# A change to a kernel

A Trainium2 kernel in raw Bass for eight cores. Each change is traced through the code before it is run; then its result is given, and at the end why.

## The inputs

From the reference program:

~~~python
kernel_name = 'mk_seq_preln_d1_jaxref_1024_656095'
def setup_inputs(seed: int = 0):
    np.random.seed(seed)
    _w = jnp.asarray
    def _L0_attn_setup():
        import jax, jax.numpy as jnp
        import numpy as np
        B, S, D = (4, 2048, 1024)
        KD, VD = (1024, 1024)
        key = jax.random.key(seed)
        ks = jax.random.split(key, 9)
        sc_in = 1.0 / np.sqrt(D)
        sc_v = 1.0 / np.sqrt(VD)
        return {'x': jax.random.normal(ks[0], (B, S, D), dtype=jnp.float32), 'Wq': jax.random.normal(ks[1], (KD, D), dtype=jnp.float32) * sc_in, 'bq': jax.random.normal(ks[2], (KD,), dtype=jnp.float32) * 0.01, 'Wk': jax.random.normal(ks[3], (KD, D), dtype=jnp.float32) * sc_in, 'bk': jax.random.normal(ks[4], (KD,), dtype=jnp.float32) * 0.01, 'Wv': jax.random.normal(ks[5], (VD, D), dtype=jnp.float32) * sc_in, 'bv': jax.random.normal(ks[6], (VD,), dtype=jnp.float32) * 0.01, 'Wo': jax.random.normal(ks[7], (D, VD), dtype=jnp.float32) * sc_v, 'bo': jax.random.normal(ks[8], (D,), dtype=jnp.float32) * 0.01}
    _L0_attn_in = _L0_attn_setup()
    def _L0_ffn_setup():
        import jax, jax.numpy as jnp
        import numpy as np
        DIM = 1024
        def _reference_tuple_inner(x, W_r, W_k, W_v, mu_r, mu_k):
            B, T, C = x.shape
            x_prev = jnp.concatenate([jnp.zeros((B, 1, C), x.dtype), x[:, :-1, :]], axis=1)
            xr = mu_r * x + (1.0 - mu_r) * x_prev
            xk = mu_k * x + (1.0 - mu_k) * x_prev
            r = jax.nn.sigmoid(jnp.einsum('btc,dc->btd', xr, W_r))
            k = jnp.einsum('btc,dc->btd', xk, W_k)
            k_act = jnp.square(jax.nn.relu(k))
            out = r * jnp.einsum('btc,dc->btd', k_act, W_v)
            new_state = x[:, -1, :]
            return (out, new_state)
        key = jax.random.key(seed)
        ks = jax.random.split(key, 6)
        B, T, C = (8, 2048, DIM)
        x = jax.random.normal(ks[0], (B, T, C), dtype=jnp.float32)
        s = 1.0 / np.sqrt(C)
        W_r = jax.random.uniform(ks[1], (C, C), jnp.float32, -s, s)
        W_k = jax.random.uniform(ks[2], (C, C), jnp.float32, -s, s)
        W_v = jax.random.uniform(ks[3], (C, C), jnp.float32, -s, s)
        mu_r = jax.random.uniform(ks[4], (C,), jnp.float32)
        mu_k = jax.random.uniform(ks[5], (C,), jnp.float32)
        return {'x': x, 'W_r': W_r, 'W_k': W_k, 'W_v': W_v, 'mu_r': mu_r, 'mu_k': mu_k}
    _L0_ffn_in = _L0_ffn_setup()
    _d = {
        "L0_attn_x": _L0_attn_in["x"],
        "L0_attn_Wq": _L0_attn_in["Wq"],
        "L0_attn_bq": _L0_attn_in["bq"],
        "L0_attn_Wk": _L0_attn_in["Wk"],
        "L0_attn_bk": _L0_attn_in["bk"],
        "L0_attn_Wv": _L0_attn_in["Wv"],
        "L0_attn_bv": _L0_attn_in["bv"],
        "L0_attn_Wo": _L0_attn_in["Wo"],
        "L0_attn_bo": _L0_attn_in["bo"],
        "L0_ffn_W_r": _L0_ffn_in["W_r"],
        "L0_ffn_W_k": _L0_ffn_in["W_k"],
        "L0_ffn_W_v": _L0_ffn_in["W_v"],
        "L0_ffn_mu_r": _L0_ffn_in["mu_r"],
        "L0_ffn_mu_k": _L0_ffn_in["mu_k"],
    }
    _x0 = _d["L0_attn_x"]
    _d["L0_attn_x"] = jax.random.normal(jax.random.fold_in(jax.random.key(seed), 1), (8, 4096, 1024), dtype=_x0.dtype)
    del _x0
    return _d
~~~

## The kernel

This version passes the check below. Parts that the changes do not touch are left out, as marked.

~~~python
import numpy as np
import ml_dtypes
import concourse.bass as bass
import concourse.mybir as mybir
from concourse.bass_utils import run_bass_kernel_spmd
F32 = mybir.dt.float32
BF16 = mybir.dt.bfloat16
AF = mybir.ActivationFunctionType
OP = mybir.AluOpType
AX = mybir.AxisListType
D = 1024
NCH = 8
class Region:
    def __init__(self, nc, base, top):
        self.nc = nc
        self.cur = base
        self.top = top
    def t(self, name, shape, dtype):
        per_part = int(np.prod(shape[1:])) * mybir.dt.size(dtype)
        addr = (self.cur + 63) & ~63
        self.cur = addr + per_part
        assert self.cur <= self.top, (
            f"SBUF overflow: {name} ends at {self.cur} > {self.top}")
        return self.nc.alloc_sbuf_tensor_at(name, shape, dtype, offset=addr)
def build_core(S):
    nc = bass.Bass("TRN2", target_bir_lowering=False)
    NU = S // 512
    NBLK = S // 128
    QG = 1024
    NG = S // QG
    SUBS = QG // 128
    TUC = 256
    NU2 = S // TUC
    assert S % QG == 0
    xd = nc.dram_tensor("x", [S, D], F32, kind="ExternalInput")
    wd = {w: nc.dram_tensor(w + "t", [D, D], F32, kind="ExternalInput")
          for w in ("wq", "wk", "wv", "wo", "wr", "wk2", "wv2")}
    bqf = nc.dram_tensor("bqf", [128, 8], F32, kind="ExternalInput")
    bkf = nc.dram_tensor("bkf", [128, 8], F32, kind="ExternalInput")
    bof = nc.dram_tensor("bof", [128, 8], F32, kind="ExternalInput")
    murf = nc.dram_tensor("murf", [128, 8], F32, kind="ExternalInput")
    mukf = nc.dram_tensor("mukf", [128, 8], F32, kind="ExternalInput")
    bvbd = nc.dram_tensor("bvb", [128, D], F32, kind="ExternalInput")
    idbd = nc.dram_tensor("idb", [128, 128], BF16, kind="ExternalInput")
    idfd = nc.dram_tensor("idf", [128, 128], F32, kind="ExternalInput")
    maskd = nc.dram_tensor("mask", [128, 128], F32, kind="ExternalInput")
    epsd = nc.dram_tensor("epsc", [128, 1], F32, kind="ExternalInput")
    yd = nc.dram_tensor("y", [S, D], F32, kind="ExternalOutput")
    sqh = nc.dram_tensor("sqh", [NCH, 128, S], BF16, kind="Internal")
    sql = nc.dram_tensor("sql", [NCH, 128, S], BF16, kind="Internal")
    skh = nc.dram_tensor("skh", [NCH, 128, S], BF16, kind="Internal")
    skl = nc.dram_tensor("skl", [NCH, 128, S], BF16, kind="Internal")
    svh = nc.dram_tensor("svh", [NBLK, 128, D], BF16, kind="Internal")
    svl = nc.dram_tensor("svl", [NBLK, 128, D], BF16, kind="Internal")
    sx1 = nc.dram_tensor("sx1", [NBLK, 128, D], F32, kind="Internal")
    xr3 = xd.ap().rearrange("(n p) m -> n p m", p=128)
    yr3 = yd.ap().rearrange("(n p) m -> n p m", p=128)
    ps_a = nc.alloc_psum_tensor("ps_a", [128, 512], F32)
    ps_b = nc.alloc_psum_tensor("ps_b", [128, 512], F32)
    ps_c = nc.alloc_psum_tensor("ps_c", [128, 1024], F32)
    ps_d = nc.alloc_psum_tensor("ps_d", [128, 1024], F32)
    ps_t1 = nc.alloc_psum_tensor("ps_t1", [128, 1024], BF16)
    ps_t2 = nc.alloc_psum_tensor("ps_t2", [128, 1024], BF16)
# ... lines 64 to 68 left out
    c_idb = nc.alloc_sbuf_tensor("c_idb", [128, 128], BF16)
    c_idf = nc.alloc_sbuf_tensor("c_idf", [128, 128], F32)
    c_mask = nc.alloc_sbuf_tensor("c_mask", [128, 128], F32)
    c_bq = nc.alloc_sbuf_tensor("c_bq", [128, 8], F32)
    c_bk = nc.alloc_sbuf_tensor("c_bk", [128, 8], F32)
    c_bo = nc.alloc_sbuf_tensor("c_bo", [128, 8], F32)
    c_mur = nc.alloc_sbuf_tensor("c_mur", [128, 8], F32)
    c_muk = nc.alloc_sbuf_tensor("c_muk", [128, 8], F32)
    c_bv = nc.alloc_sbuf_tensor("c_bv", [128, D], F32)
    c_eps = nc.alloc_sbuf_tensor("c_eps", [128, 1], F32)
# ... lines 79 to 81 left out
    NCONST = 16 * len(consts)
# ... lines 83 to 126 left out
    a_sb = [rb.t(f"a_sb{i}", [128, 512], F32) for i in range(4)]
    p_sb = [rb.t(f"p_sb{i}", [128, 512], F32) for i in range(2)]
    phi = [rb.t(f"phi{i}", [128, 512], BF16) for i in range(2)]
    plo = [rb.t(f"plo{i}", [128, 512], BF16) for i in range(2)]
    phiT = [rb.t(f"phiT{i}", [128, 512], BF16) for i in range(2)]
    ploT = [rb.t(f"ploT{i}", [128, 512], BF16) for i in range(2)]
# ... lines 133 to 205 left out
    b_p = sem_of("b_p")
    b_phi = sem_of("b_phi")
    b_plo = sem_of("b_plo")
    b_t1 = sem_of("b_t1")
    b_t2 = sem_of("b_t2")
    b_e1 = sem_of("b_e1")
    b_e2 = sem_of("b_e2")
# ... lines 213 to 252 left out
    items = []
    first_item = []
    for g in range(NG):
        first_item.append(len(items))
        for j in range(2 * (g + 1)):
            for s in range(max(0, 4 * j - 8 * g), SUBS):
                qi = g * SUBS + s
                n_k = min(512, (qi + 1) * 128 - j * 512)
                diag = (qi + 1) * 128 - j * 512 <= 512
                items.append((g, j, s, n_k, j == 0, diag))
    first_item.append(len(items))
    chunks = [(g, j) for g in range(NG) for j in range(2 * (g + 1))]
    chunk_no = {gj: n for n, gj in enumerate(chunks)}
# ... lines 266 to 270 left out
    def wsl(t, ki, mo):
        return t.ap()[:, ki * 1024 + mo * 128: ki * 1024 + (mo + 1) * 128]
    def half(t, ki, h):
        return t.ap()[:, ki * 1024 + h * 512: ki * 1024 + (h + 1) * 512]
    def ysl(t, ki):
        return t.ap()[:, ki * 512:(ki + 1) * 512]
    def ysl256(t, ki):
        return t.ap()[:, ki * 256:(ki + 1) * 256]
    def c512(t, k):
        return t.ap()[:, k * 512:(k + 1) * 512]
    def c1024(t, k):
        return t.ap()[:, k * 1024:(k + 1) * 1024]
    wA_names = ("wq", "wk", "wv")
    wC_names = ("wr", "wk2", "wv2")
    def w_rows(name, ki):
        return wd[name].ap().rearrange("(c p) m -> c p m", p=128)[ki]
    YSPLIT = 640
# ... lines 288 to 290 left out
        def load_x(u):
            if u >= 2:
                e.wait_ge(a_tp, 8 * (u - 1))
            for b in range(4):
                e.dma_start(out=c1024(xa[u % 2], b),
                            in_=xr3[u * 4 + b]).then_inc(x_ld[u % 2], 16)
# ... lines 297 to 312 left out
        def load_q(g):
            if g > 0:
                e.wait_ge(o_t, 16 * g)
            for c in range(NCH):
                e.dma_start(out=c1024(qhiT, c),
                            in_=sqh.ap()[c][:, g * QG:(g + 1) * QG]
                            ).then_inc(q_ld, 16)
                e.dma_start(out=c1024(qloT, c),
                            in_=sql.ap()[c][:, g * QG:(g + 1) * QG]
                            ).then_inc(q_ld, 16)
# ... lines 323 to 362 left out
        def load_w(n):
            if n >= 2:
                e.wait_ge(wc_hi, n - 1)
                e.wait_ge(wc_lo, n - 1)
            e.dma_start(out=stgD[n % 2].ap(),
                        in_=w_rows(wC_names[n // 8], n % 8)
                        ).then_inc(wc_ld[n % 2], 16)
        def load_x1(u):
            if u >= 1:
                e.wait_ge(f_y, u)
            for b in range(2):
                e.dma_start(out=c1024(xin, b), in_=sx1.ap()[u * 2 + b]
                            ).then_inc(xin_ld, 16)
            if u >= 2:
                e.wait_ge(y_st[u % 2], 32 * (u // 2))
            for b in range(2):
                e.dma_start(out=c1024(x1c[u % 2], b), in_=sx1.ap()[u * 2 + b]
                            ).then_inc(x1_ld[u % 2], 16)
# ... lines 381 to 390 left out
    def mm24(e, out, w_hi, w_lo, x_hi, x_lo, wf, xf):
        for k in range(NCH):
            e.matmul(out, wf(w_hi, k), xf(x_hi, k), start=(k == 0),
                     stop=False)
            e.matmul(out, wf(w_hi, k), xf(x_lo, k), start=False, stop=False)
            m = e.matmul(out, wf(w_lo, k), xf(x_hi, k), start=False,
                         stop=(k == NCH - 1))
        return m
    def tensor_prog(e):
# ... lines 400 to 450 left out
        def qk(i):
            g, j, s, n_k, first, diag = items[i]
            n = chunk_no[(g, j)]
            li = i - first_item[g]
            if li == 0:
                e.wait_ge(q_ld, 256 * (g + 1))
# ... lines 457 to 462 left out
            else:
                e.wait_ge(a_qkf, 16 * NU)
            out = psS[li % 2].ap()[:, 0:n_k]
            for k in range(NCH):
                qh = qhiT.ap()[:, k * 1024 + s * 128:k * 1024 + (s + 1) * 128]
                ql = qloT.ap()[:, k * 1024 + s * 128:k * 1024 + (s + 1) * 128]
                kh = khiT[n % 2].ap()[:, k * 512:k * 512 + n_k]
                kl = kloT[n % 2].ap()[:, k * 512:k * 512 + n_k]
                e.matmul(out, qh, kh, start=(k == 0), stop=False)
                e.matmul(out, qh, kl, start=False, stop=False)
                m = e.matmul(out, ql, kh, start=False, stop=(k == NCH - 1))
            m.then_inc(b_qk, 1)
        def rest(i):
            g, j, s, n_k, first, diag = items[i]
            n = chunk_no[(g, j)]
            li = i - first_item[g]
            p = li % 2
            nkb = n_k // 128
            e.wait_ge(b_phi, i + 1)
            if li > 0:
                e.wait_ge(b_e1, i)
            elif g > 0:
                e.wait_ge(o_te, 16 * g)
            for kb in range(nkb):
                m = e.transpose(psT[0].ap()[:, kb * 128:(kb + 1) * 128],
                                phi[p].ap()[:, kb * 128:(kb + 1) * 128],
                                c_idb.ap())
            m.then_inc(b_t1, 1)
            e.wait_ge(b_plo, i + 1)
            if li > 0:
                e.wait_ge(b_e2, i)
            for kb in range(nkb):
                m = e.transpose(psT[1].ap()[:, kb * 128:(kb + 1) * 128],
                                plo[p].ap()[:, kb * 128:(kb + 1) * 128],
                                c_idb.ap())
            m.then_inc(b_t2, 1)
            e.wait_ge(b_e1, i + 1)
            e.wait_ge(b_e2, i + 1)
# ... lines 501 to 518 left out
        for g in range(NG):
            i0, i1 = first_item[g], first_item[g + 1]
            for i in range(i0, i0 + 3):
                qk(i)
# ... lines 523 to 568 left out
            if c == 0:
                e.wait_ge(f_y, u + 1)
            t = nt[0]
            nt[0] += 1
            if t >= 2:
                tp_free(t - 2)
            else:
                e.wait_ge(o_e4, 16 * NG)
            for b in range(2):
                m = e.transpose(
                    psS[t % 2].ap()[:, b * 128:(b + 1) * 128],
                    y2c[u % 2].ap()[:, b * 1024 + c * 128:
                                    b * 1024 + (c + 1) * 128], c_idf.ap())
            m.then_inc(f_tp, 1)
        def tp_free(t):
            kind, n = tp_kind[t]
            e.wait_ge(f_ev if kind == "y" else f_x1, n + 1)
        def hfree(n):
            if n < 4:
                e.wait_ge(o_at, 16 * NG)
                return
            u, k = divmod(n - 4, 24)
            done = (f_sig, f_relu, f_of)[k // 8]
            e.wait_ge(done, 8 * u + k % 8 + 1)
        for c in range(NCH):
            chunk(0, c)
        for u in range(NU2):
            p = u % 2
            fi = 0
            for st in range(3):
                if u == 0:
                    e.wait_ge(wc_hi, 8 * (st + 1))
                    e.wait_ge(wc_lo, 8 * (st + 1))
                for mo in range(NCH):
                    n = 24 * u + 8 * st + mo
                    hfree(n)
                    out = psH[n % 4][:, 0:256]
                    x_hi = (xr_hi[p], xk_hi[p], k2_hi)[st]
                    x_lo = (xr_lo[p], xk_lo[p], k2_lo)[st]
                    for k in range(NCH):
                        if mo == 0 and st == 0:
                            e.wait_ge(f_hi, 16 * u + 2 * k + 2)
                            e.wait_ge(f_lo, 16 * u + 2 * k + 2)
                        if mo == 0 and st == 2:
                            e.wait_ge(f_kh, 8 * u + k + 1)
                            e.wait_ge(f_kl, 8 * u + k + 1)
                        e.matmul(out, wsl(wC_hi[st], k, mo), ysl256(x_hi, k),
                                 start=(k == 0), stop=False)
                        e.matmul(out, wsl(wC_hi[st], k, mo), ysl256(x_lo, k),
                                 start=False, stop=False)
                        m = e.matmul(out, wsl(wC_lo[st], k, mo),
                                     ysl256(x_hi, k), start=False,
                                     stop=(k == NCH - 1))
                    m.then_inc((f_r, f_k, f_v)[st], 1)
                    if st == 2:
                        e.wait_ge(f_of, 8 * u + mo + 1)
                        t = nt[0]
                        nt[0] += 1
                        tp_free(t - 2)
                        for b in range(2):
                            m = e.transpose(
                                psS[t % 2].ap()[:, b * 128:(b + 1) * 128],
                                of32.ap()[:, b * 128:(b + 1) * 128],
                                c_idf.ap())
                        m.then_inc(f_tb, 1)
                    if fi % 3 == 2 and u + 1 < NU2:
                        chunk(u + 1, fi // 3)
                    fi += 1
    def c_psS(i):
        return psS[i].ap()
    tp_kind = [("y", c) for c in range(8)]
    for u in range(NU2):
        fi = 0
        for st in range(3):
            for mo in range(NCH):
                if st == 2:
                    tp_kind.append(("o", 8 * u + mo))
                if fi % 3 == 2 and u + 1 < NU2:
                    tp_kind.append(("y", 8 * (u + 1) + fi // 3))
                fi += 1
    tp_slot = {kn: t for t, kn in enumerate(tp_kind)}
    def vector_prog(e):
        e.wait_ge(c_ld, NCONST)
        def ln_a(u):
            x = xa[u % 2]
            e.wait_ge(x_ld[u % 2], 64 * (u // 2 + 1))
            for b in range(4):
                for h in range(2):
                    e.bn_stats(bnA.ap()[:, (b * 2 + h) * 6:
                                        (b * 2 + h + 1) * 6],
                               x.ap()[:, b * 1024 + h * 512:
                                      b * 1024 + (h + 1) * 512])
            e.drain()
            for b in range(4):
                e.bn_aggr(mvA.ap()[:, b * 2:(b + 1) * 2],
                          bnA.ap()[:, b * 12:(b + 1) * 12]).then_inc(a_mv, 1)
            e.wait_ge(a_sq, u + 1)
            e.reciprocal(rinvA.ap(), rstA.ap())
            e.drain()
            for b in range(4):
                m = e.tensor_scalar(c1024(x, b), c1024(x, b),
                                    mvA.ap()[:, b * 2:b * 2 + 1],
                                    rinvA.ap()[:, b:b + 1],
                                    op0=OP.subtract, op1=OP.mult)
            m.then_inc(a_y, 1)
        def front_a(u):
            if u > 0:
                e.wait_ge(a_ylo_g, u)
            for c in range(NCH):
                e.wait_ge(a_tp, 8 * u + c + 1)
                e.tensor_copy(c512(yT, c), psS[c % 2].ap()
                              ).then_inc(a_ev, 1)
            e.drain()
            e.tensor_copy(yT_hi.ap(), yT.ap()).then_inc(a_yhi, 1)
            e.drain()
            e.tensor_tensor(yT_lo.ap()[:, YSPLIT:4096],
                            yT.ap()[:, YSPLIT:4096],
                            yT_hi.ap()[:, YSPLIT:4096],
                            op=OP.subtract).then_inc(a_ylo_v, 1)
        def back_a(u):
            for mo in range(16):
                i = 16 * u + mo
                p = i % 2
                if i >= 2:
                    e.wait_ge(a_sth[p], 16 * (i // 2))
                    e.wait_ge(a_stl[p], 16 * (i // 2))
                    e.wait_ge(a_qkl, i - 1)
                e.wait_ge(a_qk, i + 1)
                bias = c_bq if mo < 8 else c_bk
                e.tensor_scalar(qk_f[p].ap(), psS[p].ap(),
                                bias.ap()[:, mo % 8:mo % 8 + 1], None,
                                op0=OP.add).then_inc(a_qkf, 1)
                e.drain()
                e.tensor_copy(qk_h[p].ap(), qk_f[p].ap()).then_inc(a_qkh, 1)
            for b in range(4):
                i = 4 * u + b
                p = i % 2
                if i >= 2:
                    e.wait_ge(a_svh[p], 16 * (i // 2))
                    e.wait_ge(a_svl[p], 16 * (i // 2))
                    e.wait_ge(a_vl, i - 1)
                e.wait_ge(a_v, i + 1)
                e.tensor_tensor(v_f[p].ap(), psO[p].ap(), c_bv.ap(),
                                op=OP.add).then_inc(a_vf, 1)
                e.drain()
                e.tensor_copy(v_h[p].ap(), v_f[p].ap()).then_inc(a_vh, 1)
        ln_a(0)
        front_a(0)
        if NU > 1:
            ln_a(1)
        back_a(0)
        for u in range(1, NU):
            front_a(u)
            if u + 1 < NU:
                ln_a(u + 1)
            back_a(u)
        for n in range(8):
            e.wait_ge(wo_ld[n % 2], 16 * (n // 2 + 1))
            e.tensor_copy(c1024(wo_hi, n), stgC[n % 2].ap()).then_inc(wo_h, 1)
            e.drain()
            e.tensor_tensor(wo_lo.ap()[:, n * 1024 + 512:(n + 1) * 1024],
                            stgC[n % 2].ap()[:, 512:1024],
                            wo_hi.ap()[:, n * 1024 + 512:(n + 1) * 1024],
                            op=OP.subtract).then_inc(wo_v, 1)
        sub_ph = [0] * SUBS
        for i, (g, j, s, n_k, first, diag) in enumerate(items):
            li = i - first_item[g]
            p = li % 2
            a = a_sb[li % 4].ap()
            if li == 0:
                sub_ph = [0] * SUBS
            e.wait_ge(b_abs, i + 1)
            if diag:
                e.tensor_tensor(a[:, n_k - 128:n_k], a[:, n_k - 128:n_k],
                                c_mask.ap(), op=OP.add)
                e.drain()
            c_old = 2 * s + sub_ph[s]
            c_new = 2 * s + 1 - sub_ph[s]
            sub_ph[s] = 1 - sub_ph[s]
            if i > 0:
                e.wait_ge(b_p, i)
            if first:
                e.tensor_reduce(nmr.ap()[:, c_new:c_new + 1], a[:, 0:n_k],
                                axis=AX.X, op=OP.max, negate=True)
                e.drain()
            else:
                e.tensor_scalar(js.ap()[:, 0:n_k], a[:, 0:n_k], -1.0,
                                nmr.ap()[:, c_old:c_old + 1], op0=OP.mult,
                                op1=OP.min,
                                accum_out=nmr.ap()[:, c_new:c_new + 1])
                e.drain()
                e.tensor_tensor(nmnew.ap()[:, 1:2],
                                nmr.ap()[:, c_new:c_new + 1],
                                nmr.ap()[:, c_old:c_old + 1],
                                op=OP.subtract)
            e.tensor_scalar(nm32.ap(), nmr.ap()[:, c_new:c_new + 1], 1.0 / 32,
                            None, op0=OP.mult).then_inc(b_st, 1)
            e.wait_ge(b_p, i + 1)
            e.tensor_copy(phi[p].ap()[:, 0:n_k], p_sb[p].ap()[:, 0:n_k]
                          ).then_inc(b_phi, 1)
            e.wait_ge(b_t1, i + 1)
            e.tensor_copy(phiT[p].ap()[:, 0:n_k], psT[0].ap()[:, 0:n_k]
                          ).then_inc(b_e1, 1)
            e.wait_ge(b_t2, i + 1)
            e.tensor_copy(ploT[p].ap()[:, 0:n_k], psT[1].ap()[:, 0:n_k]
                          ).then_inc(b_e2, 1)
            e.wait_ge(b_pv, i + 1)
            osl = c1024(o_sb, s)
            lsl = lr.ap()[:, s:s + 1]
            if first:
                if li == 0 and g > 0:
                    e.wait_ge(o_mm, 16 * g)
                e.tensor_copy(osl, psO[p].ap()).then_inc(b_o, 1)
                e.tensor_copy(lsl, lpart[p].ap()).then_inc(b_l, 1)
            else:
                e.scalar_tensor_tensor(osl, osl, alph[p].ap(), psO[p].ap(),
                                       op0=OP.mult, op1=OP.add
                                       ).then_inc(b_o, 1)
                e.scalar_tensor_tensor(lsl, lsl, alph[p].ap(), lpart[p].ap(),
                                       op0=OP.mult, op1=OP.add
                                       ).then_inc(b_l, 1)
            if diag:
                e.drain()
                e.reciprocal(linv.ap(), lsl)
                e.drain()
                e.tensor_scalar(osl, osl, linv.ap(), None, op0=OP.mult
                                ).then_inc(b_n, 1)
                e.drain()
            if i + 1 == first_item[g + 1]:
                for t in range(16):
                    c = t % 8
                    if t == 0:
                        e.wait_ge(o_l, 8 * (g + 1))
                        e.wait_ge(o_h, 8 * (g + 1))
                    e.wait_ge(o_t, 16 * g + t + 1)
                    dst = (oTb_hi, oTb_lo)[t // 8]
                    e.tensor_copy(c1024(dst, c), psT[t % 2].ap()
                                  ).then_inc(o_te, 1)
                for t in range(16 * g, 16 * (g + 1)):
                    mo = t % 8
                    e.wait_ge(o_mm, t + 1)
                    if t >= 2:
                        e.wait_ge(o_t4, t - 1)
                    e.tensor_scalar(at_bk[t % 2].ap(), psH[t % 4],
                                    c_bo.ap()[:, mo:mo + 1], None,
                                    op0=OP.add).then_inc(o_at, 1)
                    e.wait_ge(o_t4, t + 1)
                    if t >= 2:
                        e.wait_ge(o_acc[t % 2], 16 * (t // 2))
                    e.tensor_copy(at_bk2[t % 2].ap(), psS[t % 2].ap()
                                  ).then_inc(o_e4, 1)
        e.wait_ge(o_acc[0], 16 * 8 * NG)
        e.wait_ge(o_acc[1], 16 * 8 * NG)
        e.memset(sliv.ap(), 0.0)
        def ln_c(u):
            e.wait_ge(xin_ld, 32 * (u + 1))
            for b in range(2):
                for h in range(2):
                    e.bn_stats(bnD.ap()[:, (b * 2 + h) * 6:
                                        (b * 2 + h + 1) * 6],
                               xin.ap()[:, b * 1024 + h * 512:
                                        b * 1024 + (h + 1) * 512])
            e.drain()
            for b in range(2):
                e.bn_aggr(mvD.ap()[:, b * 2:(b + 1) * 2],
                          bnD.ap()[:, b * 12:(b + 1) * 12]).then_inc(f_mv, 1)
            e.wait_ge(f_sq, u + 1)
            e.reciprocal(rinvD.ap(), rstD.ap())
            e.drain()
            for b in range(2):
                m = e.tensor_scalar(c1024(y2c[u % 2], b), c1024(xin, b),
                                    mvD.ap()[:, b * 2:b * 2 + 1],
                                    rinvD.ap()[:, b:b + 1],
                                    op0=OP.subtract, op1=OP.mult)
            m.then_inc(f_y, 1)
        def chunk(u, c):
            n = 8 * u + c
            yc = y2Tc[c % 2].ap()
            t = tp_slot[("y", n)]
            if c == 0 and u >= 2:
                e.wait_ge(f_k, 8 * (u - 1))
            if n >= 2:
                e.wait_ge(f_lo, 2 * (n - 1))
            e.drain()
            e.tensor_copy(yc[:, 0:1], sliv.ap()[:, c:c + 1])
            e.wait_ge(f_tp, n + 1)
            e.tensor_copy(yc[:, 1:257], psS[t % 2].ap()[:, 0:256]
                          ).then_inc(f_ev, 1)
            e.drain()
            e.tensor_copy(sliv.ap()[:, c:c + 1], yc[:, 256:257])
            e.tensor_tensor(d1c.ap(), yc[:, 1:257], yc[:, 0:256],
                            op=OP.subtract)
            e.drain()
            e.scalar_tensor_tensor(xrf[c % 2].ap(), d1c.ap(),
                                   c_mur.ap()[:, c:c + 1], yc[:, 0:256],
                                   op0=OP.mult, op1=OP.add)
            e.scalar_tensor_tensor(xkf[c % 2].ap(), d1c.ap(),
                                   c_muk.ap()[:, c:c + 1], yc[:, 0:256],
                                   op0=OP.mult, op1=OP.add)
            e.drain()
            e.tensor_copy(ysl256(xr_hi[u % 2], c), xrf[c % 2].ap()
                          ).then_inc(f_hi, 1)
            e.tensor_copy(ysl256(xk_hi[u % 2], c), xkf[c % 2].ap()
                          ).then_inc(f_hi, 1)
        ln_c(0)
        for c in range(NCH):
            chunk(0, c)
        for u in range(NU2):
            p = u % 2
            if u + 1 < NU2:
                ln_c(u + 1)
            fi = 0
            for st in range(3):
                if st == 2:
                    e.wait_ge(x1_ld[p], 32 * (u // 2 + 1))
                for mo in range(NCH):
                    n = 24 * u + 8 * st + mo
                    if st == 1:
                        e.wait_ge(f_t, 8 * u + mo + 1)
                        e.tensor_copy(ysl256(k2_hi, mo), t_sb[mo % 2].ap()
                                      ).then_inc(f_kh, 1)
                    if st == 2:
                        t = tp_slot[("o", 8 * u + mo)]
                        e.wait_ge(f_v, 8 * u + mo + 1)
                        e.wait_ge(f_sig, 8 * u + mo + 1)
                        e.tensor_tensor(of32.ap(), psH[n % 4][:, 0:256],
                                        y2c_r(u, mo), op=OP.mult
                                        ).then_inc(f_of, 1)
                        e.wait_ge(f_tb, 8 * u + mo + 1)
                        xs = bass.AP(x1c[p], mo * 128,
                                     [[2048, 128], [1024, 2], [1, 128]])
                        ps3 = bass.AP(psS[t % 2], 0,
                                      [[512, 128], [128, 2], [1, 128]])
                        e.tensor_tensor(xs, ps3, xs, op=OP.add
                                        ).then_inc(f_x1, 1)
                    if fi % 3 == 2 and u + 1 < NU2:
                        chunk(u + 1, fi // 3)
                    fi += 1
    def y2c_r(u, mo):
        return ysl256(y2c[u % 2], mo)
    def scalar_prog(e):
        e.wait_ge(c_ld, NCONST)
        def sqrt_a(u):
            e.wait_ge(a_mv, 4 * (u + 1))
            if u > 0:
                e.wait_ge(a_y, u)
            e.activation(rstA.ap(), bass.AP(mvA, 1, [[8, 128], [2, 4]]),
                         AF.Sqrt, bias=c_eps.ap()).then_inc(a_sq, 1)
        sqrt_a(0)
        for n in range(24):
            e.wait_ge(wa_ld[n % 3], 16 * (n // 3 + 1))
            e.copy(c1024(wA_hi[n // 8], n % 8), stgA[n % 3].ap()
                   ).then_inc(wa_hi, 1)
        sqrt_a(1)
        for u in range(NU):
            if u >= 1 and u + 1 < NU:
                sqrt_a(u + 1)
            for mo in range(16):
                i = 16 * u + mo
                p = i % 2
                dst_h, dst_l = ((sqh, sql), (skh, skl))[mo // 8]
                cols = slice(u * 512, (u + 1) * 512)
                e.wait_ge(a_qkh, i + 1)
                e.dma_start(out=dst_h.ap()[mo % 8][:, cols], in_=qk_h[p].ap()
                            ).then_inc(a_sth[p], 16)
                e.wait_ge(a_qkl, i + 1)
                e.dma_start(out=dst_l.ap()[mo % 8][:, cols], in_=qk_l[p].ap()
                            ).then_inc(a_stl[p], 16)
            for b in range(4):
                i = 4 * u + b
                p = i % 2
                e.wait_ge(a_vh, i + 1)
                e.dma_start(out=svh.ap()[i], in_=v_h[p].ap()
                            ).then_inc(a_svh[p], 16)
                e.wait_ge(a_vl, i + 1)
                e.dma_start(out=svl.ap()[i], in_=v_l[p].ap()
                            ).then_inc(a_svl[p], 16)
        def abs_of(i):
            g, j, s, n_k, first, diag = items[i]
            li = i - first_item[g]
            e.wait_ge(b_qk, i + 1)
            e.activation(a_sb[li % 4].ap()[:, 0:n_k],
                         psS[li % 2].ap()[:, 0:n_k], AF.Abs
                         ).then_inc(b_abs, 1)
        for p in range(2):
            e.wait_ge(a_svl[p], 16 * 2 * NU)
            e.wait_ge(a_stl[p], 16 * 8 * NU)
            e.wait_ge(a_svh[p], 16 * 2 * NU)
            e.wait_ge(a_sth[p], 16 * 8 * NU)
        for g in range(NG):
            i0, i1 = first_item[g], first_item[g + 1]
            abs_of(i0)
            abs_of(i0 + 1)
            for i in range(i0, i1):
                _, j, s, n_k, first, diag = items[i]
                p = (i - i0) % 2
                if i + 2 < i1:
                    abs_of(i + 2)
                e.wait_ge(b_st, i + 1)
                if i >= 2:
                    e.wait_ge(b_l, i - 1)
                    e.wait_ge(b_plo, i - 1)
                if not first:
                    e.activation(alph[p].ap(), nmnew.ap()[:, 1:2], AF.Exp,
                                 scale=1.0 / 32)
                e.activation(p_sb[p].ap()[:, 0:n_k],
                             a_sb[(i - i0) % 4].ap()[:, 0:n_k], AF.Exp,
                             scale=1.0 / 32, bias=nm32.ap(),
                             accum_out=lpart[p].ap()).then_inc(b_p, 1)
            e.wait_ge(b_n, SUBS * (g + 1))
            e.wait_ge(b_qk, i1)
            for c in range(NCH):
                e.copy(bass.AP(o_hi, c * 128, [[8192, 128], [1024, 8],
                                               [1, 128]]),
                       bass.AP(o_sb, c * 128, [[8192, 128], [1024, 8],
                                               [1, 128]])).then_inc(o_h, 1)
        def sqrt_c(u):
            e.wait_ge(f_mv, 2 * (u + 1))
            if u > 0:
                e.wait_ge(f_y, u)
            e.activation(rstD.ap(), bass.AP(mvD, 1, [[4, 128], [2, 2]]),
                         AF.Sqrt, bias=c_eps.ap()).then_inc(f_sq, 1)
        def w_hi_c(n):
            e.wait_ge(wc_ld[n % 2], 16 * (n // 2 + 1))
            e.copy(c1024(wC_hi[n // 8], n % 8), stgD[n % 2].ap()
                   ).then_inc(wc_hi, 1)
        sqrt_c(0)
        for n in range(16):
            w_hi_c(n)
        for u in range(NU2):
            p = u % 2
            if u + 1 < NU2:
                sqrt_c(u + 1)
            for st in range(2):
                if u == 0 and st == 1:
                    for n in range(16, 24):
                        w_hi_c(n)
                for mo in range(NCH):
                    n = 24 * u + 8 * st + mo
                    ps = psH[n % 4][:, 0:256]
                    k = 8 * u + mo
                    if st == 0:
                        e.wait_ge(f_r, k + 1)
                        e.activation(y2c_r(u, mo), ps, AF.Sigmoid
                                     ).then_inc(f_sig, 1)
                        continue
                    e.wait_ge(f_k, k + 1)
                    if k >= 2:
                        e.wait_ge(f_t, k - 1)
                    e.activation(e_sb[mo % 2].ap(), ps, AF.Relu
                                 ).then_inc(f_relu, 1)
                    e.wait_ge(f_relu, k + 1)
                    if k >= 2:
                        e.wait_ge(f_kh, k - 1)
                        e.wait_ge(f_kl, k - 1)
                    e.activation(t_sb[mo % 2].ap(), e_sb[mo % 2].ap(),
                                 AF.Square).then_inc(f_t, 1)
            e.wait_ge(f_x1, 8 * (u + 1))
            for b in range(2):
                e.dma_start(out=yr3[u * 2 + b], in_=c1024(x1c[p], b)
                            ).then_inc(y_st[p], 16)
    def gpsimd_prog(e):
        e.wait_ge(c_ld, NCONST)
        def w_lo(n):
            w, k = n // 8, n % 8
            e.wait_ge(wa_hi, n + 1)
            e.tensor_tensor(c1024(wA_lo[w], k), stgA[n % 3].ap(),
                            c1024(wA_hi[w], k), op=OP.subtract
                            ).then_inc(wa_lo, 1)
        def y_lo(u):
            e.wait_ge(a_yhi, u + 1)
            e.tensor_tensor(yT_lo.ap()[:, 0:YSPLIT], yT.ap()[:, 0:YSPLIT],
                            yT_hi.ap()[:, 0:YSPLIT], op=OP.subtract
                            ).then_inc(a_ylo_g, 1)
        y_lo(0)
        for n in range(24):
            w_lo(n)
        for u in range(NU):
            if u > 0:
                y_lo(u)
            for mo in range(16):
                i = 16 * u + mo
                p = i % 2
                e.wait_ge(a_qkh, i + 1)
                if i >= 2:
                    e.wait_ge(a_stl[p], 16 * (i // 2))
                e.tensor_tensor(qk_l[p].ap(), qk_f[p].ap(), qk_h[p].ap(),
                                op=OP.subtract).then_inc(a_qkl, 1)
            for b in range(4):
                i = 4 * u + b
                p = i % 2
                e.wait_ge(a_vh, i + 1)
                if i >= 2:
                    e.wait_ge(a_svl[p], 16 * (i // 2))
                e.tensor_tensor(v_l[p].ap(), v_f[p].ap(), v_h[p].ap(),
                                op=OP.subtract).then_inc(a_vl, 1)
        for n in range(8):
            e.wait_ge(wo_h, n + 1)
            e.tensor_tensor(wo_lo.ap()[:, n * 1024:n * 1024 + 512],
                            stgC[n % 2].ap()[:, 0:512],
                            wo_hi.ap()[:, n * 1024:n * 1024 + 512],
                            op=OP.subtract).then_inc(wo_g, 1)
        for i, (g, j, s, n_k, first, diag) in enumerate(items):
            p = (i - first_item[g]) % 2
            e.wait_ge(b_phi, i + 1)
            if i >= 2:
                e.wait_ge(b_t2, i - 1)
            e.tensor_tensor(plo[p].ap()[:, 0:n_k], p_sb[p].ap()[:, 0:n_k],
                            phi[p].ap()[:, 0:n_k], op=OP.subtract
                            ).then_inc(b_plo, 1)
            if i + 1 < first_item[g + 1]:
                continue
            for c in range(NCH):
                e.wait_ge(o_h, 8 * g + c + 1)
                lay = [[8192, 128], [1024, 8], [1, 128]]
                e.tensor_tensor(bass.AP(o_lo, c * 128, lay),
                                bass.AP(o_sb, c * 128, lay),
                                bass.AP(o_hi, c * 128, lay),
                                op=OP.subtract).then_inc(o_l, 1)
            e.wait_ge(base_ld, 128 * (g + 1))
            for h in range(2):
                for mo in range(NCH):
                    t = 16 * g + 8 * h + mo
                    e.wait_ge(o_e4, t + 1)
                    e.dma_start(
                        out=bass.AP(sx1, (g * 8 + h * 4) * 128 * 1024
                                    + mo * 128, [[1024, 128],
                                                 [128 * 1024, 4], [1, 128]]),
                        in_=bass.AP(at_bk2[t % 2], 0,
                                    [[512, 128], [128, 4], [1, 128]]),
                        accum_op=OP.add).then_inc(o_acc[t % 2], 16)
        def w_lo_c(n):
            w, k = n // 8, n % 8
            e.wait_ge(wc_hi, n + 1)
            e.tensor_tensor(c1024(wC_lo[w], k), stgD[n % 2].ap(),
                            c1024(wC_hi[w], k), op=OP.subtract
                            ).then_inc(wc_lo, 1)
        def mix_lo(u, c):
            n = 8 * u + c
            e.wait_ge(f_hi, 2 * n + 2)
            e.tensor_tensor(ysl256(xr_lo[u % 2], c), xrf[c % 2].ap(),
                            ysl256(xr_hi[u % 2], c), op=OP.subtract
                            ).then_inc(f_lo, 1)
            e.tensor_tensor(ysl256(xk_lo[u % 2], c), xkf[c % 2].ap(),
                            ysl256(xk_hi[u % 2], c), op=OP.subtract
                            ).then_inc(f_lo, 1)
        for n in range(8):
            w_lo_c(n)
        for c in range(NCH):
            mix_lo(0, c)
        for n in range(8, 16):
            w_lo_c(n)
        for u in range(NU2):
            fi = 0
            for st in range(3):
                if u == 0 and st == 1:
                    for n in range(16, 24):
                        w_lo_c(n)
                for mo in range(NCH):
                    if st == 1:
                        k = 8 * u + mo
                        e.wait_ge(f_kh, k + 1)
                        if u > 0 and mo == 0:
                            e.wait_ge(f_v, 8 * u)
                        e.tensor_tensor(ysl256(k2_lo, mo), t_sb[mo % 2].ap(),
                                        ysl256(k2_hi, mo), op=OP.subtract
                                        ).then_inc(f_kl, 1)
                    if fi % 3 == 2 and u + 1 < NU2:
                        mix_lo(u + 1, fi // 3)
                    fi += 1
    with nc.Block() as block:
        @block.sync
        def _(eng):
            sync_prog(eng)
        @block.tensor
        def _(eng):
            tensor_prog(eng)
        @block.vector
        def _(eng):
            vector_prog(eng)
        @block.scalar
        def _(eng):
            scalar_prog(eng)
        @block.gpsimd
        def _(eng):
            gpsimd_prog(eng)
    return nc
def _host_prep(inputs, S):
    f32 = np.float32
    w = {}
    w["wqt"] = np.ascontiguousarray(inputs["L0_attn_Wq"].T.astype(f32))
    w["wkt"] = np.ascontiguousarray(inputs["L0_attn_Wk"].T.astype(f32))
    w["wvt"] = np.ascontiguousarray(inputs["L0_attn_Wv"].T.astype(f32))
    w["wot"] = np.ascontiguousarray(inputs["L0_attn_Wo"].T.astype(f32))
    w["wrt"] = np.ascontiguousarray(inputs["L0_ffn_W_r"].T.astype(f32))
    w["wk2t"] = np.ascontiguousarray(inputs["L0_ffn_W_k"].T.astype(f32))
    w["wv2t"] = np.ascontiguousarray(inputs["L0_ffn_W_v"].T.astype(f32))
    def fm(v):
        return np.ascontiguousarray(np.asarray(v, f32).reshape(8, 128).T)
    w["bqf"] = fm(inputs["L0_attn_bq"])
    w["bkf"] = fm(inputs["L0_attn_bk"])
    w["bof"] = fm(inputs["L0_attn_bo"])
    w["murf"] = fm(inputs["L0_ffn_mu_r"])
    w["mukf"] = fm(inputs["L0_ffn_mu_k"])
    w["bvb"] = np.ascontiguousarray(
        np.broadcast_to(np.asarray(inputs["L0_attn_bv"], f32)[None, :],
                        (128, D)))
    w["idb"] = np.eye(128, dtype=ml_dtypes.bfloat16)
    w["epsc"] = np.full((128, 1), 1e-5, f32)
    w["idf"] = np.eye(128, dtype=f32)
    mask = np.zeros((128, 128), f32)
    iu = np.triu_indices(128, 1)
    mask[iu] = -1.0e30
    w["mask"] = mask
    return w
def kernel(**inputs):
    x = np.asarray(inputs["L0_attn_x"], np.float32)
    Bsz, S, _ = x.shape
    assert Bsz == 8
    nc = build_core(S)
    shared = _host_prep(inputs, S)
    in_maps = []
    for b in range(Bsz):
        m = dict(shared)
        m["x"] = np.ascontiguousarray(x[b])
        in_maps.append(m)
    res = run_bass_kernel_spmd(nc, in_maps, core_ids=list(range(8)))
    return np.stack([np.asarray(r["y"], np.float32) for r in res.results],
                    axis=0)
~~~

## The check

Each version is built for the chip and then run in the instruction-level simulator with its race detector on. The run must end, and the outputs must be finite and agree with the reference within bounds. A version can fail by a data race, a semaphore race, a deadlock, NaN or inf, wrong values, a read of memory that it has not written, or a refusal by the build. The simulator fills memory that was never written with NaN and refuses most reads of bytes that still belong to an earlier tile. The race detector takes semaphore waits and drains, with what follows from them, as order. Queue order serves between TensorE's matmuls and transposes, except in the row-tile case below; on another engine it does not order a compute instruction's write after an earlier compute instruction's read, whatever the distance. It also counts as data races, when nothing orders them, two engines on one PSUM bank and 32-partition quadrant, reads included; two matmuls from different row tiles of one tiling mode into one bank and quadrant; and two Pool instructions in which different Q7 cores both read or both write the same 16 partitions, the cores being counted from each operand's start partition. A wait on an engine's compute instruction covers its earlier compute instructions. Most reads of SBUF or PSUM bytes last written under another tensor's name are refused, padding included.

## Change 1, to the kernel above

~~~diff
--- before.py
+++ after.py
@@ -766,6 +766,11 @@
             e.wait_ge(b_p, i + 1)
             e.tensor_copy(phi[p].ap()[:, 0:n_k], p_sb[p].ap()[:, 0:n_k]
                           ).then_inc(b_phi, 1)
+            if i >= 2:
+                e.wait_ge(b_t2, i - 1)
+            e.tensor_tensor(plo[p].ap()[:, 0:n_k], p_sb[p].ap()[:, 0:n_k],
+                            phi[p].ap()[:, 0:n_k], op=OP.subtract
+                            ).then_inc(b_plo, 1)
             e.wait_ge(b_t1, i + 1)
             e.tensor_copy(phiT[p].ap()[:, 0:n_k], psT[0].ap()[:, 0:n_k]
                           ).then_inc(b_e1, 1)
@@ -1069,13 +1074,6 @@
                             wo_hi.ap()[:, n * 1024:n * 1024 + 512],
                             op=OP.subtract).then_inc(wo_g, 1)
         for i, (g, j, s, n_k, first, diag) in enumerate(items):
-            p = (i - first_item[g]) % 2
-            e.wait_ge(b_phi, i + 1)
-            if i >= 2:
-                e.wait_ge(b_t2, i - 1)
-            e.tensor_tensor(plo[p].ap()[:, 0:n_k], p_sb[p].ap()[:, 0:n_k],
-                            phi[p].ap()[:, 0:n_k], op=OP.subtract
-                            ).then_inc(b_plo, 1)
             if i + 1 < first_item[g + 1]:
                 continue
             for c in range(NCH):
~~~

### Trace

1. The diff, hunk by hunk.
   - Hunk 1, `vector_prog`: after the copy into `phi[p]`, it adds a wait on `b_t2` at `i - 1` for i >= 2, and a `tensor_tensor` that reads `p_sb[p]` and `phi[p]`, writes `plo[p]` and increments `b_plo`. The columns are 0:n_k.
   - Hunk 2, `gpsimd_prog`: it removes the same subtract, together with `p`, the wait `b_phi >= i + 1` and the wait on `b_t2`. The group-end block stays.

2. Operand legality. `p_sb` is `[128, 512]` F32, and `phi` and `plo` are `[128, 512]` BF16, all in SBUF. Each starts at partition 0, so VectorE's two SBUF inputs share a start quadrant. The unchanged line for `wo_lo` is the same operation on VectorE. The operands are legal, and nothing new is allocated.

3. Who writes `p_sb[p]` before the moved read? ScalarE's Exp does, with `.then_inc(b_p, 1)`. VectorE runs `e.wait_ge(b_p, i + 1)` just before the phi copy. At i = 0 it waits for 1, at i = 5 for 6, and at the last item for the full count. This read is ordered.

4. Who writes `phi[p]` before the moved read? The line directly above does:
   `e.tensor_copy(phi[p].ap()[:, 0:n_k], ...).then_inc(b_phi, 1)`.
   The old subtract ran on another engine behind `e.wait_ge(b_phi, i + 1)`. That wait is removed and has no counterpart on VectorE. Is there any order between the copy and the subtract?
   - i = 0: g = 0, j = 0, s = 0, n_k = 128, p = 0. The added `if i >= 2` is false. The queue holds the copy to `phi[0][:, 0:128]`, then the subtract reading `phi[0][:, 0:128]`. No wait and no drain lies between them.
   - i = 1: p = 1, n_k = 256, and again nothing lies between.
   - i = 5: the wait is `b_t2 >= 4`, met when TensorE has transposed `plo` of item 3. That depends on `b_phi >= 4`, the copy of item 3, and says nothing of item 5's copy.
   - Last item i = N - 1: the wait is `b_t2 >= N - 2`, again about an item two back.

   The increment of `b_phi` is awaited by TensorE in `rest`, but VectorE never waits on it.

5. Does VectorE's pipeline flush close this? The Trainium skill's page on VectorE perf modes says the flush after each operation does not make a same-engine read after write safe. It measured the tail of a freshly written tile read stale with no semaphore between two consecutive operations. An explicit `e.drain()` or a wait is what the race detector counts, and the kernel has one at every comparable place printed, such as `qk_f` to `qk_h` and `wo_hi` to `wo_lo`. Here there is neither, so the write and read of `phi[p]` are unordered, in every item.

6. Overwrite of `plo[p]`: the last reader is TensorE's transpose of item i-2, which increments `b_t2` to i-1. The added wait asks for exactly that, and within it the earlier VectorE write to the slot is also covered, because the transpose waited on `b_plo`. At a group start the slot may be the one used by item i-1. The previous group's VectorE iteration ended after `e.wait_ge(b_t2, i + 1)` in its own terms, so that transpose is done too. This closes.

7. Overwrite of `phi[p]` and `p_sb[p]` by item i+2: ScalarE waits `b_plo >= i + 1` before the Exp of item i+2, so the subtract of item i has finished. VectorE's copy for i+2 waits `b_p >= i + 3`, which follows from it. The new reads are therefore ordered before later overwrites inside a group.

8. Deadlock? At item i VectorE increments `b_phi`, then `b_plo`, and only then waits `b_t1` and `b_t2` at i+1. TensorE's `rest(i)` needs `b_phi` and `b_plo` at i+1, both already issued. The `b_t2 >= i - 1` wait was already implied by VectorE's own wait in item i-2. No cycle appears.

9. Semaphores: `b_plo` now has one incrementing engine in the printed lines, and its count remains one per item. GpSimd's remaining block still waits `o_h` before reading `o_sb` and `o_hi`, and ScalarE increments that after `b_n`. In every group, ScalarE also waits `b_qk` at i1 first. `load_kv` and part of `rest` are left out, but neither can put a wait between two adjacent VectorE instructions.

10. Weighing. The only fault found is step 4: a read after write on `phi[p]` with no wait or drain, certain on every schedule and met first at item 0. Stale or unwritten data would be its consequence, but the missing order is the primary fault. The forecast is a data race on `phi0`, between VectorE's copy and its added subtract.

Verdict before the run: it fails with a data race (chance of passing: 4 in 100).

### Result

The version failed with a data race.

~~~text
RaceCondition: Single-core race (core 0)
READ(phi0_103) without proper synchronization with prior op WRITE(phi0_103) which is DVE instruction #556, but this READ is only synchronized with DVE instructions through #555.
Prior Instruction I-30180 : DVE TensorCopy out=[dt.bfloat16@phi0_103_set:[[512, 128], [1, 128]]] in=[dt.float32@p_sb0_101_set:[[512, 128], [1, 128]]]  update:S[b_phi]++1
Current Instruction I-30181 : DVE TensorTensor out=[dt.bfloat16@plo0_105_set:[[512, 128], [1, 128]]] in=[dt.float32@p_sb0_101_set:[[512, 128], [1, 128]], dt.bfloat16@phi0_103_set:[[512, 128], [1, 128]]] op=AluOpType.subtract  update:S[b_plo]++1
~~~

## Trying a fix

Step 4 of the trace already found this. DVE instruction #556 is the TensorCopy that writes `phi0_103` and increments `b_phi`; the TensorTensor after it reads `phi0_103` while synchronized only through #555. Both cover 128 columns, as at item 0. One `e.drain()` between them supplies the order in every item.

~~~diff
--- before.py
+++ after.py
@@ -767,4 +767,5 @@
             e.tensor_copy(phi[p].ap()[:, 0:n_k], p_sb[p].ap()[:, 0:n_k]
                           ).then_inc(b_phi, 1)
+            e.drain()
             if i >= 2:
                 e.wait_ge(b_t2, i - 1)
~~~

The drain finishes the copy before the subtract reads `phi[p]`, at every item. It adds no semaphore count and no space, and it waits on no other engine, so no cycle arises. Reuse is covered: Exp of item i + 2 waits for `b_plo` at i + 1, and `b_t2` guards `plo[p]`. Every printed group has an even number of items, so slots alternate across groups. The remaining risk is a buffer laid over these in the left-out lines. Chance of passing: 93 in 100.

The patched version passed the check.

The run bears out the missing order on `phi[p]` and shows no second fault, and the reuse that the forecast weighed passed too; the patched version was not run on a chip. The drain cures the fault and keeps the whole change. A wait on VectorE for `b_phi` at i + 1 before the subtract would cover the copy as well; it was not run.

## Why change 1 failed

The deciding rule, from the message and the check's text, is that VectorE queue order does not order a read after an earlier write; a wait or a drain must. Before the change, the subtract ran on GpSimd behind `e.wait_ge(b_phi, i + 1)`, which covered the copy. The Trainium skill's PSUM page says that a drain waits for the engine to go fully idle, so the patch is a cure.

Whether a chip would be harmed is unclear. The skill's VectorE page says such a pair is not safe and measured stale reads of a `[P,1]` statistic and of a tile's tail. This subtract instead starts at column 0 and reads all the columns that the copy wrote, 0:n_k; neither version was run on a chip.

The trace in hindsight. The forecast was right, and step 4 decided it.

Step 5 is false in "Here there is neither", and step 10 repeats it in "with no wait or drain": for i >= 2 the added `e.wait_ge(b_t2, i - 1)` does lie between the two operations, though it does not cover the copy. Step 6 is false in "the slot may be the one used by item i-1": group g has 8(2g + 1) + 4 = 16g + 12 items, an even count, so a group start reuses the slot of item i - 2.

The patched version's pass settles, in the simulator, the doubts on `plo` reuse, `p_sb` and `phi` reuse, deadlock and operand legality. Step 9 set the left-out lines aside soundly.

To carry over. When an operation moves onto the queue of the engine that produces its input, TensorE aside, check that the cross-engine wait it loses is replaced by a drain or a wait covering that very producer; a wait on an item two back does not.
